# Names of the zeroing semaphore and of the second-layer product helpers in the quad pipeline of a graph-network kernel

A Trainium2 kernel in raw Bass, reviewed for correctness before it was run.

## The reference

~~~python
import numpy as np
import jax
import jax.numpy as jnp
def _softmax(x, axis=-1):
    return jax.nn.softmax(x, axis=axis)
def _gelu(x):
    return jax.nn.gelu(x, approximate=True)
def _silu(x):
    return jax.nn.silu(x)
def _sigmoid(x):
    return jax.nn.sigmoid(x)
def _layernorm(x, axis=-1, eps=1e-05):
    m = jnp.mean(x, axis=axis, keepdims=True)
    v = jnp.var(x, axis=axis, keepdims=True)
    return (x - m) / jnp.sqrt(v + eps)
def _scatter_add(tgt, idx, src, axis=0):
    return tgt.at[idx].add(src)
def _segment_sum(src, seg, n):
    return jax.ops.segment_sum(src, seg, n)
kernel_name = 'mk_gnn_preln_d1_gnn_r8_ac0864'
def setup_inputs(seed: int=0):
    np.random.seed(seed)
    _w = jnp.asarray
    def _rec_inputs():
        import jax
        import jax.numpy as jnp
        _gk = jax.random.key(seed)
        x = -0.0005121 + 1.001 * jax.random.normal(jax.random.fold_in(_gk, 1), (12500, 64), jnp.float32)
        src = jax.random.randint(jax.random.fold_in(_gk, 2), (200000,), 0, 12500, jnp.int32)
        dst = jnp.minimum((12500 * jax.random.uniform(jax.random.fold_in(_gk, 3), (200000,)) ** 2.0).astype(jnp.int32), 99999)
        _o = jnp.argsort(dst, stable=True)
        src = src[_o]
        dst = dst[_o]
        return (x, src, dst)
    x, src, dst = _rec_inputs()
    def _L0_gnn_setup():
        import jax, jax.numpy as jnp
        import numpy as np
        N_NODES = 6250
        N_EDGES = 100000
        D_FEAT = 64
        D_HID = 128
        key = jax.random.key(seed)
        k_hid, k_w1, k_w2, k_src, k_dst = jax.random.split(key, 5)
        hid = jax.random.normal(k_hid, (N_NODES, D_FEAT), dtype=jnp.float32)
        W1 = jax.random.normal(k_w1, (2 * D_FEAT, D_HID), dtype=jnp.float32) * (1.0 / np.sqrt(2 * D_FEAT))
        b1 = jnp.zeros((D_HID,), dtype=jnp.float32)
        W2 = jax.random.normal(k_w2, (D_HID, D_FEAT), dtype=jnp.float32) * (1.0 / np.sqrt(D_HID))
        b2 = jnp.zeros((D_FEAT,), dtype=jnp.float32)
        src_idx = jax.random.randint(k_src, (N_EDGES,), 0, N_NODES, dtype=jnp.int64 if jax.config.jax_enable_x64 else jnp.int32)
        dst_idx = jax.random.randint(k_dst, (N_EDGES,), 0, N_NODES, dtype=jnp.int64 if jax.config.jax_enable_x64 else jnp.int32)
        return {'hid': hid, 'W1': W1, 'b1': b1, 'W2': W2, 'b2': b2, 'src_idx': src_idx, 'dst_idx': dst_idx}
    _L0_gnn_all = _L0_gnn_setup()
    _L0_gnn_in = {k: v for k, v in _L0_gnn_all.items() if k in ('W1', 'b1', 'W2', 'b2')}
    del _L0_gnn_all
    return {'x': x, 'src': src, 'dst': dst, 'L0_gnn_W1': _L0_gnn_in['W1'], 'L0_gnn_b1': _L0_gnn_in['b1'], 'L0_gnn_W2': _L0_gnn_in['W2'], 'L0_gnn_b2': _L0_gnn_in['b2']}
def reference(x, src, dst, L0_gnn_W1, L0_gnn_b1, L0_gnn_W2, L0_gnn_b2):
    import jax
    import jax.numpy as jnp
    def _L0_gnn_ref(hid, W1, b1, W2, b2, src_idx, dst_idx):
        import jax, jax.numpy as jnp
        import numpy as np
        N_NODES = 6250
        N_EDGES = 100000
        D_FEAT = 64
        D_HID = 128
        n_nodes = hid.shape[0]
        e = jnp.concatenate([hid[src_idx], hid[dst_idx]], axis=1)
        m = jax.nn.relu(e @ W1 + b1) @ W2 + b2
        s = jax.ops.segment_sum(m, dst_idx, num_segments=n_nodes)
        cnt = jax.ops.segment_sum(jnp.ones((m.shape[0],), dtype=m.dtype), dst_idx, num_segments=n_nodes)
        return s / jnp.maximum(cnt, 1.0)[:, None]
    h = jnp.maximum(_layernorm(x, axis=-1), 0.0)
    x = x + _L0_gnn_ref(h, L0_gnn_W1, L0_gnn_b1, L0_gnn_W2, L0_gnn_b2, src, dst)
    return x
_drawn_inputs = setup_inputs
def setup_inputs(seed=0):
    import zlib
    import numpy as np
    out = dict(_drawn_inputs(seed))
    spreads = {'L0_gnn_b1': (0.0, 0.1), 'L0_gnn_b2': (0.0, 0.1)}
    factors = {}
    for name, (base, spread) in spreads.items():
        noise = np.random.default_rng([zlib.crc32(name.encode()), seed]).standard_normal(out[name].shape)
        drawn = base * np.exp(spread * noise) if base else spread * noise
        out[name] = jnp.asarray(drawn.astype(out[name].dtype))
    for name, factor in factors.items():
        out[name] = (out[name] * factor).astype(out[name].dtype)
    return out
~~~

## The kernel before

This version passed the check below.

Parts that the change does not touch are left out, as marked.

~~~python
from contextlib import ExitStack
import concourse.bass as bass
from concourse import mybir
F32 = mybir.dt.float32
BF16 = mybir.dt.bfloat16
I32 = mybir.dt.int32
ALU = mybir.AluOpType
ACT = mybir.ActivationFunctionType
AX = mybir.AxisListType
NODES, FEAT, HID, EDGES = 12500, 64, 128, 200000
EPS = 1e-5
NP = 125
NT = NODES // NP
GT = 10
GROUPS = NT // GT
SPLIT = 112
XT = 20
LOADS = NT // XT
GC = GT * FEAT
WIN = 128
QE = 512
QUADS = -(-EDGES // QE)
FULL = EDGES // QE
REST = EDGES - FULL * QE
CHUNKS = -(-EDGES // 128)
QT = -(-QUADS // 128)
RING = 12
PAD = 65535
MOST = NODES // WIN + 2
ACOLS = 12800
LEAD = 9
MEMBERS = 4
BT = 4
BATCHES = NT // BT
STORES = (0, 6, 12, 18, 23, BATCHES)
SHARED = tuple(range(1, 22, 2))
EARLY = 4
LAG = 4
CENTRED, HS, STAGES = 4, 3, 3
def gnn_kernel(nc, x, src, dst, W1, b1, W2, b2, out):
    p_table = nc.dram_tensor("p_table", [NODES, HID], F32).ap()
    q_table = nc.dram_tensor("q_table", [NODES + WIN, HID], F32).ap()
    ctx = ExitStack()
    with ctx:
        def sb(name, shape, dt=F32):
            return ctx.enter_context(nc.sbuf_tensor(name, shape, dt))
        def sem(name):
            return ctx.enter_context(nc.semaphore(name))
        def sems(names):
            return [sem(n) for n in names.split()]
        ident = sb("ident", [128, 128])
# ... lines 52 to 58 left out
        xs = sb("xs", [NP, NT, FEAT])
        area = sb("area", [128, ACOLS])
        count = area[0:1, :]
        def of_area(rows, at, k, cols, **dims):
# ... lines 63 to 69 left out
        eps = sb("eps", [NP, 1])
        acc = sb("acc", [128, ACOLS])
        NE = QT * QE
        src_i, dst_i, src_f, dst_f = (acc[:, k * NE:(k + 1) * NE] for k in range(4))
        src_i, dst_i = (a.bitcast(I32).rearrange("p (t e) -> p t e", t=QT) for a in (src_i, dst_i))
        src_f, dst_f = (a.rearrange("p (t e) -> p t e", t=QT) for a in (src_f, dst_f))
# ... lines 76 to 86 left out
        g = sb("g", [128, RING, 4 * HID])
        qw = sb("qw", [WIN, RING, HID])
        rows = g[:, :, :].rearrange("p k c -> p (k c)")
        scaled = rows[0:NP, :].rearrange("p (b t f) -> p b t f", t=BT, f=FEAT)
        centred = [rows[0:NP, k * GC:(k + 1) * GC].rearrange("p (t f) -> p t f", t=GT) for k in range(CENTRED)]
        windows_of = g[0:1, 1, :].bitcast(I32)
        member = sb("member", [128, MEMBERS, 4, WIN])
        squares = member[0:NP, 0:3, :, :].rearrange("p k c w -> p (k c w)")[:, 0:2 * GC] \
            .rearrange("p (k t f) -> p k t f", k=2, t=GT)
        member16 = sb("member16", [128, MEMBERS, 4, WIN], BF16)
        spread = sb("spread", [WIN, 2, 4, 128])
        z = sb("z", [128, 2, 4 * HID])
        r = sb("r", [128, 2, 4 * HID])
        most, inverse = mean, total
        count_t = b1_all[:, 0:NT]
        sums_u = w1[:, 0, :, :]
        sums_c = spans_i.bitcast(F32)[:, :].rearrange("o (k w) -> o k w", w=WIN)
        zeros = spread[:, 1, 3, :]
        real = r[:, 0, :]
        bank = [ctx.enter_context(nc.psum_tensor(f"bank{i}", [128, 512], F32)) for i in range(8)]
        z_bank, u_bank, t_bank = bank[0:2], bank[2:4], [bank[4 + k][:, :].bitcast(BF16) for k in (0, 1)]
        c_bank = bank[6:8]
        h_bank, rows_bank = bank[0:2], [bank[2:5], bank[5:8]]
        rows_ready, rows_in, rows_used, w_loaded, m_made, m_copied, m_turned, m_spread, q_spread, z_made, r_made, \
            u_made, u_moved, c_moved, v_made, v_added, item_done, all_added = sems(
                "rows_ready rows_in rows_used w_loaded m_made m_copied m_turned m_spread q_spread z_made r_made "
                "u_made u_moved c_moved v_made v_added item_done all_added")
        high_done, real_done, span_done, span_psum, span_done_i, widest_done, windows_shifted, windows_counted = sems(
            "high_done real_done span_done span_psum span_done_i widest_done windows_shifted windows_counted")
        eps_there = sem("eps_there")
        consts, pads, w1_zero, zeroed, w_in, b1_in, w2_in, b2_in, src_in, dst_in, q_pad = sems(
            "consts pads w1_zero zeroed w_in b1_in w2_in b2_in src_in dst_in q_pad")
        dst_cast, src_cast, low_done, base_psum, base_done, windows, dst_psum, src_psum, dst_table, src_table = sems(
            "dst_cast src_cast low_done base_psum base_done windows dst_psum src_psum dst_table src_table")
        x_in = [sem(f"x_in{n}") for n in range(LOADS)]
        total_done, mean_done, centred_done, sq_done, ss_done, std_done, rstd_done, h_done = sems(
            "total_done mean_done centred_done sq_done ss_done std_done rstd_done h_done")
        ht_psum, ht_done, p_psum, q_psum, p_staged, q_staged = sems("ht_psum ht_done p_psum q_psum p_staged q_staged")
        p_out, q_out = ([sem(f"{table}_out{k}") for k in range(STAGES)] for table in "pq")
        all_out = [32 * len(range(k, GROUPS, STAGES)) for k in range(STAGES)]
        q_all_out = [32 * len(range((k - GROUPS) % STAGES, GROUPS, STAGES)) for k in range(STAGES)]
        u_zero, count_zero = sems("u_zero count_zero")
        idx_ready, member_done, member16_done, t_psum, c_psum, spread_done, zq_done, z_done, r_done, u_psum, v_psum, \
            v_done, c_done, c_copied, u_copied = sems(
                "idx_ready member_done member16_done t_psum c_psum spread_done zq_done z_done r_done u_psum v_psum "
                "v_done c_done c_copied u_copied")
        gathered = [sem(f"gathered{k}") for k in range(RING)]
        window_in = [sem(f"window_in{k}") for k in range(RING)]
        b2_zero, count_in, most_done, inverse_done, o_psum, scaled_done, added_done, res_done, out_done = sems(
            "b2_zero count_in most_done inverse_done o_psum scaled_done added_done res_done out_done")
        block = ctx.enter_context(nc.Block())
        x_v = x.rearrange("(p t) f -> p t f", t=NT)
        out_v = out.rearrange("(p t) f -> p t f", t=NT)
        p_v = p_table.rearrange("(p t) h -> p t h", t=NT)
        q_v = q_table[0:NODES, :].rearrange("(p t) h -> p t h", t=NT)
        def columns_of(table, t):
            return table[:, QE * t:QE * (t + 1)].rearrange("e (q c) -> e c q", c=4)
        def tile_of(b):
            return b[:, :].rearrange("e (c q) -> e c q", c=4)
        def parts(rows):
            return [(m, 4 * m, min(4, rows - 4 * m)) for m in range(-(-rows // 4))]
        def rounds(eng, first, last, step):
            whole = (last - first) // RING
            with eng.Fori(0, whole) as i:
                for j in range(first, first + RING):
                    step(i * RING + j, j % RING, i + j // RING)
            for n in range(first + whole * RING, last):
                step(n, n % RING, n // RING)
        def chunks_of(n):
            return CHUNKS - 4 * n if isinstance(n, int) and n == QUADS - 1 else 4
        def if_one_window(eng, fast, general):
            eng.wait_ge(widest_done, 1)
            most_nodes = eng.value_load(widest[0:1, 0:1], min_val=0, max_val=NODES - 1)
            with eng.If(most_nodes < WIN):
                fast()
            with eng.Else():
                general()
        def window_start(eng, low_n, j):
            return nc.s_assert_within(eng.snap(low_n + j * WIN), 0, NODES - 1, skip_runtime_bounds_check_because=
                                      "the quad's windows start at or below its largest dst")
        def first_rows_in(eng):
            for k in range(RING):
                eng.wait_ge(gathered[k], 64)
# ... lines 170 to 188 left out
        def _(sp):
# ... lines 190 to 207 left out
            sp.wait_ge(zeroed, 1)
            sp.dma_start(q_table[NODES:NODES + WIN, :], zeros[0:WIN, :]).then_inc(q_pad, 16)
            for table, staged, stored, first in ((p_v, p_staged, p_out, 0), (q_v, q_staged, q_out, GROUPS)):
                for n in range(GROUPS):
# ... lines 212 to 216 left out
            for k in range(STAGES):
                sp.wait_ge(q_out[k], q_all_out[k])
            sp.dma_start(count.rearrange("o (p c) -> o p c", p=128), zeros[:, 0:ACOLS // 128]).then_inc(count_zero, 16)
            sp.wait_ge(q_pad, 16)
            sp.wait_ge(windows, 1)
            def load_window(n, k, use):
                sp.wait_ge(zq_done, done(n - RING))
                at = sp.value_load(base_i[0:1, bass.ds(n, 1)], min_val=0, max_val=NODES - 1)
# ... lines 225 to 246 left out
        def _(pool):
# ... lines 248 to 261 left out
            nc.gpsimd.memset(ones16[:, :], 1.0).then_inc(consts, 1)
            nc.gpsimd.memset(zeros[:, :], 0.0).then_inc(zeroed, 1)
            nc.gpsimd.iota(shift[:, :], pattern=[[WIN, MOST]], base=0, channel_multiplier=0,
                           allow_small_or_imprecise_dtypes=True).then_inc(consts, 1)
            def centre(n):
# ... lines 267 to 270 left out
                nc.gpsimd.tensor_tensor(centred[n % CENTRED], xs[:, s, :],
                                        mean[:, s].unsqueeze(2).to_broadcast([NP, GT, FEAT]),
                                        ALU.subtract).then_inc(centred_done, 1)
            def square(n):
# ... lines 275 to 282 left out
            for k in range(1, STAGES):
                pool.wait_ge(p_out[k], all_out[k])
            def gather(n, k, use):
                ready = pool.to_reg(n + 1)
                pool.wait_ge(p_out[0], all_out[0])
# ... lines 288 to 312 left out
        def _(act):
            nc.scalar.preload_act_table(ACT.Sqrt)
            act.dma_start(b1_all[:, :], b1.rearrange("(o h) -> o h", o=1).to_broadcast([NP, HID])).then_inc(b1_in, 16)
            act.wait_ge(w1_zero, 2)
            for half in (0, 1):
                act.dma_start(w1[FEAT * half:FEAT * (half + 1), half, :, :],
                              W1.rearrange("(a f) h -> f a h", a=2)).then_inc(w_in, 16)
            act.dma_start(w2[:, 0:FEAT], W2).then_inc(w2_in, 16)
            act.wait_ge(b2_zero, 1)
            act.dma_start(b2_row[:, 0:FEAT], b2.rearrange("(o f) -> o f", o=1)).then_inc(b2_in, 16)
            def root_of(n):
                act.wait_ge(ss_done, n + 1)
                nc.scalar.activation(stats[:, n % 2, 1, :], stats[:, n % 2, 0, :], ACT.Sqrt, bias=eps[:, :],
                                     scale=1.0 / FEAT).then_inc(std_done, 1)
            def ht_of(n):
                act.wait_ge(ht_psum, n + 1)
                nc.scalar.copy(ht[n][:, 0:4, :],
                               h_bank[0][:, 0:4 * NP].rearrange("p (i n) -> p i n", i=4)).then_inc(ht_done, 1)
                nc.scalar.copy(ht[n][:, 4, :], h_bank[1][:, 0:NP]).then_inc(ht_done, 1)
            def p_of(n):
                act.wait_ge(p_psum, n + 1)
                if n >= STAGES:
                    act.wait_ge(p_out[n % STAGES], 32 * (n // STAGES))
                for m, t, w in parts(GT):
                    nc.scalar.copy(stage[n % STAGES][:, t:t + w, :],
                                   rows_bank[n % 2][m][0:NP, 0:HID * w].rearrange("p (t h) -> p t h", t=w))\
                        .then_inc(p_staged, 1)
            act.wait_ge(eps_there, 1)
            root_of(0)
            for t in range(QT):
                act.wait_ge(src_psum, t + 1)
                nc.scalar.copy(columns_of(src_e, t), tile_of(bank[2 + t])).then_inc(src_table, 1)
            for n in range(GROUPS + 2):
                if 1 <= n < GROUPS:
                    root_of(n)
                if 1 <= n <= GROUPS:
                    ht_of(n - 1)
                if n >= 2:
                    p_of(n - 2)
            act.wait_ge(src_table, QT)
            for n in range(RING):
                nc.scalar.copy(idx[:, n, :], src_e[:, n * 4:n * 4 + 4]).then_inc(idx_ready, 1)
            act.wait_ge(base_psum, 1)
            nc.scalar.copy(base[:, :], bank[0][:, :]).then_inc(base_done, 1)
            act.wait_ge(dst_table, QT)
            act.wait_ge(zeroed, 1)
            nc.scalar.copy(acc[:, :], zeros[:, 0:1].to_broadcast([128, ACOLS])).then_inc(u_zero, 1)
            for credit in (member16_done, spread_done, r_done, c_copied, u_copied):
                act.sem_inc(credit, RING)
            def indices_of(n, k):
                act.wait_ge(z_done, done(n - RING))
                nc.scalar.copy(idx[:, k, :], src_e[:, bass.ds(n * 4, 4)]).then_inc(idx_ready, 1)
            def spread_of(n, k, use):
                act.wait_ge(t_psum, done(n))
                act.wait_ge(zq_done, done(n - 2))
                w = 128 * chunks_of(n)
                nc.scalar.copy(spread[:, k % 2, :, :].rearrange("p c e -> p (c e)")[:, 0:w],
                               t_bank[k % 2][:, 0:w]).then_inc(spread_done, 1)
            def copy_counts(n, k, use):
                act.wait_ge(c_psum, done(n))
                act.wait_ge(v_psum, done(n - 4))
                act.wait_ge(c_done, done(n - 4))
                nc.scalar.copy(sums_c[:, k % 4, :], c_bank[k % 2][0:1, 0:WIN]).then_inc(c_copied, 1)
            def copy_sums(n, k, use):
                act.wait_ge(u_psum, done(n))
                act.wait_ge(v_psum, done(n - 2))
                nc.scalar.copy(sums_u[:, k % 2, :], u_bank[k % 2][:, 0:WIN]).then_inc(u_copied, 1)
            def relu(n, k, use):
                w = HID * chunks_of(n)
                act.wait_ge(z_done, done(n))
                act.wait_ge(u_psum, done(n - 2))
                nc.scalar.activation(r[:, k % 2, 0:w], z[:, k % 2, 0:w], ACT.Relu).then_inc(r_done, 1)
            def member16_of(n, k, use):
                act.wait_ge(member_done, done(n))
                act.wait_ge(u_psum, done(n - MEMBERS))
                c = chunks_of(n)
                nc.scalar.copy(member16[:, k % MEMBERS, 0:c, :], member[:, k % MEMBERS, 0:c, :]).then_inc(member16_done, 1)
            def quads(n, k, use):
                here = isinstance(n, int)
                if not here or RING <= n + LEAD < QUADS:
                    indices_of(n + LEAD, (k + LEAD) % RING)
                if here and n == 2:
                    act.wait_ge(q_pad, 16)
                    act.wait_ge(count_zero, 16)
                if not here or 1 <= n <= QUADS:
                    spread_of(n - 1, (k - 1) % RING, 0)
                if here and n == 1:
                    act.wait_ge(span_done_i, 1)
                    act.wait_ge(widest_done, 1)
                if not here or 1 <= n <= QUADS:
                    copy_counts(n - 1, (k - 1) % RING, 0)
                if not here or 3 <= n <= QUADS + 2:
                    copy_sums(n - 3, (k - 3) % RING, 0)
                if not here or 2 <= n <= QUADS + 1:
                    relu(n - 2, (k - 2) % RING, 0)
                if not here or n < QUADS:
                    member16_of(n, k, 0)
            def fast():
                for n in range(LAG):
                    quads(n, n, 0)
                rounds(act, LAG, QUADS - LEAD, quads)
                for n in range(QUADS - LEAD, QUADS + LAG):
                    quads(n, n % RING, n // RING)
            def general():
                first_rows_in(act)
                def indices_general(n):
                    act.wait_ge(rows_used, n + 1)
                    nc.scalar.copy(idx[:, 0, :], src_e[:, bass.ds(n * 4, 4)]).then_inc(rows_ready, 1)
                def window_general(n, j, m):
                    act.wait_ge(m_made, m)
                    nc.scalar.copy(member16[:, 0, :, :], member[:, 0, :, :]).then_inc(m_copied, 1)
                    act.wait_ge(m_turned, m)
                    nc.scalar.copy(spread[:, 0, :, :].rearrange("p c e -> p (c e)"), t_bank[0][:, 0:512])\
                        .then_inc(m_spread, 1)
                    act.wait_ge(z_made, m)
                    nc.scalar.activation(r[:, 0, :], z[:, 0, :], ACT.Relu).then_inc(r_made, 1)
                    act.wait_ge(u_made, m)
                    nc.scalar.copy(sums_u[:, 0, :], u_bank[0][:, 0:WIN]).then_inc(u_moved, 1)
                    nc.scalar.copy(sums_c[:, 0, :], c_bank[0][0:1, 0:WIN]).then_inc(c_moved, 1)
                items(act, indices_general, window_general)
            if_one_window(act, fast, general)
# ... lines 434 to 440 left out
        def _(dve):
# ... lines 442 to 450 left out
            def normalise(n):
# ... lines 452 to 457 left out
                nc.vector.scalar_tensor_tensor(hs[n % HS], centred[n % CENTRED], 0.0,
                                               rstd.unsqueeze(2).to_broadcast([NP, GT, FEAT]),
                                               ALU.max, ALU.mult).then_inc(h_done, 1)
            def rel_of(t):
                dve.wait_ge(dst_psum, t + 1)
                w = base[:, 128 * t:128 * (t + 1)].rearrange("e (o q) -> e o q", o=1)
                nc.vector.tensor_tensor(columns_of(rel_e, t), tile_of(bank[t % 2]), w.to_broadcast([128, 4, 128]),
                                        ALU.subtract).then_inc(dst_table, 1)
            def smallest():
# ... lines 467 to 502 left out
            for n in range(GROUPS):
# ... lines 504 to 509 left out
                for m, t, w in parts(GT):
                    nc.vector.tensor_tensor(stage[k][:, t:t + w, :],
                                            rows_bank[n % 2][m][0:NP, 0:HID * w].rearrange("p (t h) -> p t h", t=w),
                                            b1_all[:, :].unsqueeze(1).to_broadcast([NP, w, HID]),
                                            ALU.add).then_inc(q_staged, 1)
                if n < QT:
                    rel_of(n)
            for credit in (member_done, z_done, v_done, c_done):
                dve.sem_inc(credit, RING)
            def members_of(n, k, use):
                dve.wait_ge(u_psum, done(n - MEMBERS))
                dve.wait_ge(member16_done, done(n - MEMBERS))
                for j in range(chunks_of(n)):
                    last = nc.vector.tensor_scalar(member[:, k % MEMBERS, j, :], columns[:, :],
                                                   rel_e[:, bass.ds(n * 4 + j, 1)], None, ALU.is_equal)
                last.then_inc(member_done, 1)
            def add_rows(n, k, use):
                w = HID * chunks_of(n)
                dve.wait_ge(zq_done, done(n))
                dve.wait_ge(gathered[k], use * 64 + 16 * chunks_of(n))
                dve.wait_ge(r_done, done(n - 2))
                nc.vector.tensor_tensor(z[:, k % 2, 0:w], z_bank[k % 2][:, 0:w], g[:, k, 0:w],
                                        ALU.add).then_inc(z_done, 1)
            def window_of(n, of):
                at = dve.value_load(base_i[0:1, bass.ds(n, 1)], min_val=0, max_val=NODES - 1)
                return of[:, bass.ds(at, WIN)]
            def add_counts(n, k, use):
                c = window_of(n, count)
                dve.wait_ge(c_copied, done(n))
                dve.wait_ge(c_done, done(n - 1))
                nc.vector.tensor_tensor(c, c, sums_c[:, k % 4, :], ALU.add).then_inc(c_done, 1)
            def add_products(n, k, use):
                v = window_of(n, acc)
                dve.wait_ge(v_psum, done(n))
                dve.wait_ge(v_done, done(n - 1))
                nc.vector.tensor_tensor(v, v, u_bank[k % 2][:, 2 * WIN:3 * WIN], ALU.add).then_inc(v_done, 1)
            def scales():
                dve.wait_ge(count_in, 16)
                nc.vector.tensor_scalar(most[:, :], count_t[:, :], 1.0, None, ALU.max).then_inc(most_done, 1)
                dve.wait_ge(most_done, 1)
                nc.vector.reciprocal(inverse[:, :], most[:, :]).then_inc(inverse_done, 1)
            def quads(n, k, use):
                here = isinstance(n, int)
                if not here or n < QUADS:
                    members_of(n, k, 0)
                if here and n == 1:
                    dve.wait_ge(count_zero, 16)
                if not here or 1 <= n <= QUADS:
                    add_counts(n - 1, (k - 1) % RING, 0)
                if not here or 2 <= n <= QUADS + 1:
                    add_rows(n - 2, (k - 2) % RING, use - (1 if k < 2 else 0))
                if here and n == QUADS + 1:
                    scales()
                if here and n == 4:
                    dve.wait_ge(u_zero, 1)
                if not here or n >= 4:
                    add_products(n - 4, (k - 4) % RING, 0)
            def fast():
                for n in range(LAG):
                    quads(n, n, 0)
                rounds(dve, LAG, QUADS - LEAD, quads)
                for n in range(QUADS - LEAD, QUADS + LAG):
                    quads(n, n % RING, n // RING)
            def general():
                first_rows_in(dve)
                dve.wait_ge(span_done_i, 1)
                nc.vector.tensor_scalar(windows_of[:, :], spans_i[:, :], WIN.bit_length() - 1, None,
                                        ALU.arith_shift_right).then_inc(windows_shifted, 1)
                dve.wait_ge(windows_shifted, 1)
                nc.vector.tensor_scalar(windows_of[:, :], windows_of[:, :], 1, None, ALU.add)\
                    .then_inc(windows_counted, 1)
                dve.wait_ge(count_zero, 16)
                dve.wait_ge(u_zero, 1)
                dve.sem_inc(item_done, 1)
                dve.sem_inc(rows_used, 1)
                def window_general(n, j, m):
                    low_n = dve.value_load(base_i[0:1, bass.ds(n, 1)], min_val=0, max_val=NODES - 1)
                    at = window_start(dve, low_n, j)
                    v, c = acc[:, bass.ds(at, WIN)], count[:, bass.ds(at, WIN)]
                    gathers = dve.to_reg((n + 1) * 64)
                    dve.wait_ge(item_done, m)
                    for k in range(4):
                        last = nc.vector.tensor_scalar(member[:, 0, k, :], columns[:, :], shift[:, bass.ds(j, 1)],
                                                       rel_e[:, bass.ds(n * 4 + k, 1)], ALU.add, ALU.is_equal)
                    last.then_inc(m_made, 1)
                    dve.wait_ge(q_spread, m)
                    dve.wait_ge(rows_in, gathers)
                    nc.vector.tensor_tensor(z[:, 0, :], z_bank[0][:, :], g[:, 0, :], ALU.add).then_inc(z_made, 1)
                    dve.wait_ge(v_made, m)
                    nc.vector.tensor_tensor(v, v, u_bank[0][:, 2 * WIN:3 * WIN], ALU.add).then_inc(v_added, 1)
                    dve.wait_ge(v_added, m)
                    nc.vector.tensor_tensor(c, c, sums_c[:, 0, :], ALU.add).then_inc(item_done, 1)
                def quad_done(n):
                    dve.sem_inc(rows_used, 1)
                dve.wait_ge(item_done, items(dve, None, window_general, quad_done))
                dve.sem_inc(all_added, 1)
                scales()
            if_one_window(dve, fast, general)
            dve.wait_ge(inverse_done, 1)
            for b in range(BATCHES):
                if b in SHARED:
                    continue
                dve.wait_ge(o_psum, b + 1)
                for t in range(BT * b, BT * (b + 1)):
                    nc.vector.scalar_tensor_tensor(xs[:, t, :], bank[b % 8][0:NP, 128 * (t % BT):128 * (t % BT) + FEAT],
                                                   inverse[:, t:t + 1], xs[:, t, :],
                                                   ALU.mult, ALU.add).then_inc(res_done, 1)
        @block.tensor
        def _(pe):
            def transposed(table, t, to, psum):
                for c in range(4):
                    last = nc.tensor.transpose(to[:, 128 * c:128 * (c + 1)], table[:, t, 128 * c:128 * (c + 1)],
                                               ident[:, :])
                last.then_inc(psum, 1)
# ... lines 624 to 641 left out
            def spans_and_starts():
# ... lines 643 to 647 left out
                for t in range(QT):
                    last = nc.tensor.matmul(bank[0][:, 128 * t:128 * (t + 1)], low[:, t:t + 1].to_broadcast([128, 128]),
                                            ident[:, :], start=True, stop=True)
                last.then_inc(base_psum, 1)
# ... lines 652 to 671 left out
                products(n, 1, q_psum)
                if n < QT:
                    if n < 2:
                        pe.wait_ge(*((base_done, 1), (span_done_i, 1))[n])
                    else:
                        pe.wait_ge(dst_table, n - 1)
                    transposed(dst_f, n, bank[n % 2], dst_psum)
            pe.wait_ge(w2_in, 16)
            pe.wait_ge(b2_in, 16)
            pe.wait_ge(q_staged, 3 * GROUPS)
            for credit in (t_psum, c_psum, zq_done, u_psum, v_psum):
                pe.sem_inc(credit, RING)
            def spread_q(n, k, use):
                pe.wait_ge(spread_done, done(n))
                pe.wait_ge(window_in[k], use * 16 + 16)
                pe.wait_ge(z_done, done(n - 2))
                for j in range(chunks_of(n)):
                    last = nc.tensor.matmul(z_bank[k % 2][:, HID * j:HID * (j + 1)], spread[:, k % 2, j, :],
                                            qw[:, k, :], start=True, stop=True)
                last.then_inc(zq_done, 1)
            def sum_edges(n, k, use):
                pe.wait_ge(r_done, done(n))
                pe.wait_ge(v_done, done(n - 2))
                sums = u_bank[k % 2]
                chunks = chunks_of(n)
                for c in range(chunks):
                    last = nc.tensor.matmul(sums[:, 0:WIN], r[:, k % 2, HID * c:HID * (c + 1)],
                                            member[:, k % MEMBERS, c, :], start=c == 0, stop=c == chunks - 1)
                last.then_inc(u_psum, 1)
            def transpose_members(n, k, use):
                pe.wait_ge(member16_done, done(n))
                pe.wait_ge(spread_done, done(n - 2))
                for c in range(chunks_of(n)):
                    last = nc.tensor.transpose(t_bank[k % 2][:, 128 * c:128 * (c + 1)], member16[:, k % MEMBERS, c, :],
                                               ident16[:, :])
                last.then_inc(t_psum, 1)
                pe.wait_ge(c_copied, done(n - 2))
                for c in range(chunks_of(n)):
                    last = nc.tensor.matmul(c_bank[k % 2][0:1, 0:WIN], ones16[:, :], member16[:, k % MEMBERS, c, :],
                                            start=c == 0, stop=c == chunks_of(n) - 1)
                last.then_inc(c_psum, 1)
            def products_of(k, of_sums, of_counts):
                nc.tensor.matmul(u_bank[k][:, 2 * WIN:3 * WIN], w2[:, :], of_sums, start=True, stop=False)
                return nc.tensor.matmul(u_bank[k][:, 2 * WIN:3 * WIN], b2_row[:, :], of_counts, start=False, stop=True)
            def products_w2(n, k, use):
                pe.wait_ge(u_copied, done(n))
                pe.wait_ge(c_copied, done(n))
                products_of(k % 2, sums_u[:, k % 2, :], sums_c[:, k % 4, :]).then_inc(v_psum, 1)
            def quads(n, k, use):
                here = isinstance(n, int)
                if not here or 1 <= n <= QUADS:
                    spread_q(n - 1, (k - 1) % RING, use - (0 if k else 1))
                if not here or 2 <= n <= QUADS + 1:
                    sum_edges(n - 2, (k - 2) % RING, 0)
                if not here or n < QUADS:
                    transpose_members(n, k, 0)
                if not here or 3 <= n <= QUADS + 2:
                    products_w2(n - 3, (k - 3) % RING, 0)
            def fast():
                for n in range(LAG):
                    quads(n, n, 0)
                rounds(pe, LAG, QUADS - LEAD, quads)
                for n in range(QUADS - LEAD, QUADS + LAG):
                    quads(n, n % RING, n // RING)
                pe.wait_ge(v_done, done(QUADS - 1))
                pe.wait_ge(c_done, done(QUADS - 1))
            def general():
                def window_general(n, j, m):
                    loads = pe.to_reg(m * 16)
                    pe.wait_ge(m_copied, m)
                    for c in range(4):
                        last = nc.tensor.transpose(t_bank[0][:, 128 * c:128 * (c + 1)], member16[:, 0, c, :],
                                                   ident16[:, :])
                    last.then_inc(m_turned, 1)
                    pe.wait_ge(m_spread, m)
                    pe.wait_ge(w_loaded, loads)
                    for c in range(4):
                        last = nc.tensor.matmul(z_bank[0][:, HID * c:HID * (c + 1)], spread[:, 0, c, :], qw[:, 0, :],
                                                start=True, stop=True)
                    last.then_inc(q_spread, 1)
                    pe.wait_ge(r_made, m)
                    for c in range(4):
                        nc.tensor.matmul(u_bank[0][:, 0:WIN], r[:, 0, HID * c:HID * (c + 1)], member[:, 0, c, :],
                                         start=c == 0, stop=c == 3)
                    for c in range(4):
                        last = nc.tensor.matmul(c_bank[0][0:1, 0:WIN], ones16[:, :], member16[:, 0, c, :],
                                                start=c == 0, stop=c == 3)
                    last.then_inc(u_made, 1)
                    pe.wait_ge(u_moved, m)
                    pe.wait_ge(c_moved, m)
                    products_of(0, sums_u[:, 0, :], sums_c[:, 0, :]).then_inc(v_made, 1)
                items(pe, None, window_general)
                pe.wait_ge(all_added, 1)
            if_one_window(pe, fast, general)
            for b in range(BATCHES):
                if b >= 8:
                    if b - 8 in SHARED:
                        pe.wait_ge(scaled_done, BT * shared(b - 7))
                    else:
                        pe.wait_ge(res_done, BT * (b - 7 - shared(b - 7)))
                for t in range(BT):
                    node = slice(BT * b + t, BT * b + t + (NP - 1) * NT + 1, NT)
                    last = nc.tensor.transpose(bank[b % 8][0:NP, 128 * t:128 * (t + 1)], acc[:, node], ident[:, :])
                last.then_inc(o_psum, 1)
_INS = ["x", "src", "dst", "L0_gnn_W1", "L0_gnn_b1", "L0_gnn_W2", "L0_gnn_b2"]
def kernel(**inputs):
    import numpy as _np
    import concourse.bacc as _bacc
    from concourse import mybir as _mybir
    from concourse.bass_utils import run_bass_kernel_spmd as _run
    nc = _bacc.Bacc("TRN2", target_bir_lowering=False, num_devices=1)
    arrays, args = {}, []
    for name in _INS:
        a = _np.ascontiguousarray(inputs[name])
        arrays[f"in_{name}_dram"] = a
        args.append(nc.dram_tensor(f"in_{name}_dram", a.shape, _mybir.dt.from_np(a.dtype), kind="ExternalInput").ap())
    out = nc.dram_tensor("out_0_dram", [NODES, FEAT], F32, kind="ExternalOutput").ap()
    gnn_kernel(nc, *args, out)
    r = _run(nc, [arrays], core_ids=[0])
    return r.results[0]["out_0_dram"]
~~~

## The change

The change makes the names in the edge-aggregation stage agree with what they hold. The semaphore that marks `acc` as cleared becomes `v_zero`, because `acc` accumulates the values called v. The tensor-engine helpers that multiply the window sums and counts by W2 and b2 become `to_v` and `add_to_v`. One long ScalarE copy is also wrapped over two lines, and the emitted instruction stream is meant to stay the same.

~~~diff
--- before.py
+++ after.py
@@ -124,9 +124,9 @@
         ht_psum, ht_done, p_psum, q_psum, p_staged, q_staged = sems("ht_psum ht_done p_psum q_psum p_staged q_staged")
         p_out, q_out = ([sem(f"{table}_out{k}") for k in range(STAGES)] for table in "pq")
         all_out = [32 * len(range(k, GROUPS, STAGES)) for k in range(STAGES)]
         q_all_out = [32 * len(range((k - GROUPS) % STAGES, GROUPS, STAGES)) for k in range(STAGES)]
-        u_zero, count_zero = sems("u_zero count_zero")
+        v_zero, count_zero = sems("v_zero count_zero")
         idx_ready, member_done, member16_done, t_psum, c_psum, spread_done, zq_done, z_done, r_done, u_psum, v_psum, \
             v_done, c_done, c_copied, u_copied = sems(
                 "idx_ready member_done member16_done t_psum c_psum spread_done zq_done z_done r_done u_psum v_psum "
                 "v_done c_done c_copied u_copied")
@@ -355,9 +355,9 @@
             act.wait_ge(base_psum, 1)
             nc.scalar.copy(base[:, :], bank[0][:, :]).then_inc(base_done, 1)
             act.wait_ge(dst_table, QT)
             act.wait_ge(zeroed, 1)
-            nc.scalar.copy(acc[:, :], zeros[:, 0:1].to_broadcast([128, ACOLS])).then_inc(u_zero, 1)
+            nc.scalar.copy(acc[:, :], zeros[:, 0:1].to_broadcast([128, ACOLS])).then_inc(v_zero, 1)
             for credit in (member16_done, spread_done, r_done, c_copied, u_copied):
                 act.sem_inc(credit, RING)
             def indices_of(n, k):
                 act.wait_ge(z_done, done(n - RING))
@@ -385,9 +385,10 @@
             def member16_of(n, k, use):
                 act.wait_ge(member_done, done(n))
                 act.wait_ge(u_psum, done(n - MEMBERS))
                 c = chunks_of(n)
-                nc.scalar.copy(member16[:, k % MEMBERS, 0:c, :], member[:, k % MEMBERS, 0:c, :]).then_inc(member16_done, 1)
+                nc.scalar.copy(member16[:, k % MEMBERS, 0:c, :],
+                               member[:, k % MEMBERS, 0:c, :]).then_inc(member16_done, 1)
             def quads(n, k, use):
                 here = isinstance(n, int)
                 if not here or RING <= n + LEAD < QUADS:
                     indices_of(n + LEAD, (k + LEAD) % RING)
@@ -560,9 +561,9 @@
                     add_rows(n - 2, (k - 2) % RING, use - (1 if k < 2 else 0))
                 if here and n == QUADS + 1:
                     scales()
                 if here and n == 4:
-                    dve.wait_ge(u_zero, 1)
+                    dve.wait_ge(v_zero, 1)
                 if not here or n >= 4:
                     add_products(n - 4, (k - 4) % RING, 0)
             def fast():
                 for n in range(LAG):
@@ -578,9 +579,9 @@
                 dve.wait_ge(windows_shifted, 1)
                 nc.vector.tensor_scalar(windows_of[:, :], windows_of[:, :], 1, None, ALU.add)\
                     .then_inc(windows_counted, 1)
                 dve.wait_ge(count_zero, 16)
-                dve.wait_ge(u_zero, 1)
+                dve.wait_ge(v_zero, 1)
                 dve.sem_inc(item_done, 1)
                 dve.sem_inc(rows_used, 1)
                 def window_general(n, j, m):
                     low_n = dve.value_load(base_i[0:1, bass.ds(n, 1)], min_val=0, max_val=NODES - 1)
@@ -709,15 +710,15 @@
                 for c in range(chunks_of(n)):
                     last = nc.tensor.matmul(c_bank[k % 2][0:1, 0:WIN], ones16[:, :], member16[:, k % MEMBERS, c, :],
                                             start=c == 0, stop=c == chunks_of(n) - 1)
                 last.then_inc(c_psum, 1)
-            def products_of(k, of_sums, of_counts):
+            def to_v(k, of_sums, of_counts):
                 nc.tensor.matmul(u_bank[k][:, 2 * WIN:3 * WIN], w2[:, :], of_sums, start=True, stop=False)
                 return nc.tensor.matmul(u_bank[k][:, 2 * WIN:3 * WIN], b2_row[:, :], of_counts, start=False, stop=True)
-            def products_w2(n, k, use):
+            def add_to_v(n, k, use):
                 pe.wait_ge(u_copied, done(n))
                 pe.wait_ge(c_copied, done(n))
-                products_of(k % 2, sums_u[:, k % 2, :], sums_c[:, k % 4, :]).then_inc(v_psum, 1)
+                to_v(k % 2, sums_u[:, k % 2, :], sums_c[:, k % 4, :]).then_inc(v_psum, 1)
             def quads(n, k, use):
                 here = isinstance(n, int)
                 if not here or 1 <= n <= QUADS:
                     spread_q(n - 1, (k - 1) % RING, use - (0 if k else 1))
@@ -725,9 +726,9 @@
                     sum_edges(n - 2, (k - 2) % RING, 0)
                 if not here or n < QUADS:
                     transpose_members(n, k, 0)
                 if not here or 3 <= n <= QUADS + 2:
-                    products_w2(n - 3, (k - 3) % RING, 0)
+                    add_to_v(n - 3, (k - 3) % RING, 0)
             def fast():
                 for n in range(LAG):
                     quads(n, n, 0)
                 rounds(pe, LAG, QUADS - LEAD, quads)
@@ -758,9 +759,9 @@
                                                 start=c == 0, stop=c == 3)
                     last.then_inc(u_made, 1)
                     pe.wait_ge(u_moved, m)
                     pe.wait_ge(c_moved, m)
-                    products_of(0, sums_u[:, 0, :], sums_c[:, 0, :]).then_inc(v_made, 1)
+                    to_v(0, sums_u[:, 0, :], sums_c[:, 0, :]).then_inc(v_made, 1)
                 items(pe, None, window_general)
                 pe.wait_ge(all_added, 1)
             if_one_window(pe, fast, general)
             for b in range(BATCHES):
~~~

## The check

The check is the build for the chip, then a run in the instruction-level simulator with its race detector on. The run must end, and the outputs must be finite and agree with the reference within bounds. The ways it can end:

A. it passes
B. a data race: two accesses to the same memory (SBUF, PSUM or DRAM) that nothing orders, a PSUM bank conflict among them
C. a semaphore race: a wait that different increments can meet, or an increment or clear that is not ordered with a wait and can change what the wait sees
D. deadlock or hang: instructions wait on each other for ever, whether the build finds the cycle, the simulator stops, or the run times out
E. NaN or inf turns up in an output or on the way
F. wrong values: finite, but they differ from the reference by more than the check allows
G. a read of memory that was never written or still holds another tile's data, or an access out of bounds
H. the build refuses the kernel: no space, an operand or instruction that the hardware rules do not allow, or a check of the builder such as low-precision accumulation
I. the chip stops the program with an error

## The review, before the run

**What the diff alters.** There are three renames and one line wrap. The earlier version passed, so the questions are whether any name is left unbound or shadowed, and whether any emitted instruction moves.

**Names.**
- `v_zero, count_zero = sems("v_zero count_zero")` keeps the order and number of semaphores. No visible semaphore is already called `v_zero`; the nearest are `v_made`, `v_added`, `v_psum` and `v_done`.
- Every visible use of the old semaphore is converted: the `then_inc(v_zero, 1)` on ACT and the two DVE waits, one in `quads` and one in `general`.
- `to_v(k, of_sums, of_counts)` has two callers, `add_to_v` and the PE `window_general`. Both pass three arguments in the old order, and both append `.then_inc(v_made/v_psum, 1)` to the returned second matmul.
- `add_to_v` has one caller, in PE `quads`. The helper `products(n, 1, q_psum)` is a different function and is untouched.
- The remaining risk is a stale `u_zero` in an omitted line, which would be a NameError at build. The natural users of the signal are the `acc` clear and the DVE adders, and both are shown.

**The wrapped copy.** `nc.scalar.copy(member16[...], member[...]).then_inc(member16_done, 1)` keeps its operands and increment.

**Counts.** QUADS = 391, and the last quad has 1563 − 1560 = 3 chunks. `fast` runs n = 0..3, then a 31-trip loop over n = 4..375, then n = 376..381, then 382..394. `add_to_v(n - 3)` is emitted for n = 3..393, which is 391 calls. `add_products(n - 4)` is emitted for n = 4..394, also 391. Both match the `done(QUADS - 1)` waits and are unchanged.

**Place of least trust: the wait on `v_zero` in `fast`.** The guard is `if here and n == 4`. LAG is 4, so the first n = 4 lies inside `rounds`, where `n` is `i * RING + j` and `here` is false. The static calls are 0..3 and 376 onward, so this wait is never emitted in the fast branch.

The first `add_products` is still ordered behind the clear. ACT clears `acc`, then later runs `copy_sums(0)`, which increments `u_copied`. PE `add_to_v(0)` waits on `u_copied` and increments `v_psum`. DVE does `wait_ge(v_psum, done(n))` before the add. ACT is a strict FIFO, as the Trainium skill page "TensorE: Matmul & The Clock Gate" says, so the clear comes before that copy. The old code had the same dead wait and passed the race detector, and the rename adds or removes no edge.

**PSUM.** `to_v` writes columns 256:384 of a `u_bank` whose columns 0:128 hold the sums. Its `start=True` clears the written-bits of the whole bank (Trainium skill, "PSUM — Partial Sum Buffer"). That sum group is already closed and copied out, since `add_to_v` waits on `u_copied`. Its two matmuls are adjacent, so no other group opens between them. `sum_edges` waits `v_done` at `done(n - 2)` before reusing the bank.

**Buffer reuse.**
- `sums_u` has two slots, and `copy_sums` waits `v_psum` at `done(n - 2)`.
- `sums_c` has four slots, and `copy_counts` waits both `v_psum` and `c_done` at `done(n - 4)`.
- `zeros` lies in `spread[:, 1, 3, :]`. ACT reads it for the clear before its own later overwrite. The DMA readers are closed by the `q_pad` and `count_zero` waits at n = 2, which is a static trip, before `spread_of(1)`.

**General branch.** `dve.wait_ge(v_zero, 1)` is emitted there and is met by the single increment, which ACT issues before branching.

**Shapes, dtypes, numerics.** No operand changes, so the results equal those of the passing version.

Chances: A 96%, B 1%, C 0.5%, D 0.5%, E 0.2%, F 0.5%, G 0.2%, H 1%, I 0.1%.

Forecast: A

## The result

The version passed the check.

## Why

The diff leaves the instruction stream as it was. It renames one semaphore and two PE helpers, and wraps one ScalarE copy. The version before passed the same check, so the remaining risks are unbound names and call sites that changed meaning.

**The semaphore.** `v_zero, count_zero = sems("v_zero count_zero")` creates the same two semaphores in the same order. The shown increment, `.then_inc(v_zero, 1)`, and the two shown waits, `dve.wait_ge(v_zero, 1)`, all use the new name.

A leftover `u_zero` would raise NameError only where Python executes the line while building. `if_one_window` calls both `fast()` and `general()`, so a slip in the straight part of `general` would stop the build. A slip under `if here and n == 4` would go unseen: `fast` calls `quads` with integers 0..3 and 376..394, and trips 4..375 come from `Fori`, where `here` is false.

**What orders the clear of `acc` before the first add.** In `fast` it is not `v_zero`, because that wait is never emitted.
- ACT clears `acc` and later, in its own program, runs `copy_sums(0)`, which increments `u_copied`.
- PE runs `pe.wait_ge(u_copied, done(n))` in `add_to_v`, and its second matmul increments `v_psum`.
- DVE runs `dve.wait_ge(v_psum, done(n))` before it adds into `acc`.

Moving the clear behind the quad loop in ACT's program would break this chain, and nothing in `fast` would replace it. In `general` the wait is emitted and met by the one increment.

**The helpers.** `to_v(k, of_sums, of_counts)` keeps the parameter order and returns the second matmul. Both callers attach their increment to that return value, `v_psum` in one and `v_made` in the other. Swapping the two operands would have paired W2, which lies on 128 partitions, with the counts, which lie on one. Returning the first matmul would have let DVE read before the b2 term was in.

**Counts.** QUADS is 391. `add_to_v(n - 3)` runs for n = 3..393 and `add_products(n - 4)` for n = 4..394, which is 391 calls each.

**PSUM.** `to_v` opens its group in columns 256:384 of a bank whose columns 0:128 hold the sums. The wait on `u_copied` means the sums are already copied out, so clearing the written-bits of the bank costs nothing. `sum_edges` waits for `v_done` two quads back before it uses the bank again.

**What the evidence does not settle.** The pass does not say which branch the simulator took. For these inputs dst thins to about 8 edges per node at the top, so a quad of 512 edges spans about 64 nodes, under WIN = 128. That points to `fast`, but the lines that compute `widest` are left out. If so, `general` was built but its execution is not run. No run with the `v_zero` wait removed, or with the clear moved, is shown.

## On a chip

In `fast` the clear of `acc` is ordered before DVE's adds by ACT's program order together with later ACT increments, such as the `u_copied` and `v_psum` chain or the `c_copied` that `add_counts` waits on; no emitted wait is tied to the clear itself. The skill pages call ScalarE a strict FIFO, yet they also report same-engine read-after-write hazards on silicon when no semaphore stands between, so such reliance deserves a chip run. No chip run is shown.

## The review in hindsight

The forecast was right. The deciding step was to treat the diff as renames over a passing version, match each definition with its shown uses, and confirm that `to_v` still returns the matmul that carries the increment. The review also found that the wait under `if here and n == 4` is never emitted in `fast`, and it closed that doubt with the `u_copied` and `v_psum` chain.

One statement is too broad: "The remaining risk is a stale `u_zero` in an omitted line, which would be a NameError at build." That holds only for a line Python executes while building. The review's own trip count shows a guarded line that is never executed, where a stale name would have passed unnoticed.

## What to carry to other kernels

For a rename in a kernel that passed, match each definition with every use, and check that each helper keeps its argument order and returns the instruction that carries the increment. Then ask which lines the build really executes: a guard such as `if here and n == 4` can hide both a stale name and a missing wait when that trip falls inside a device loop. Where a wait turns out never to be emitted, find the chain that does order the accesses before relying on the wait's name.
